# Rebalancing the adaLN block: second-half query sum and last layer-2 normalisation moved to the vector engine, modulation columns split in two, Pool and tensor queues reordered

A Trainium2 kernel in raw Bass, reviewed for correctness before it was run.

## The reference

~~~python
import numpy as np
import jax
import jax.numpy as jnp
def _softmax(x, axis=-1):
    return jax.nn.softmax(x, axis=axis)
def _gelu(x):
    return jax.nn.gelu(x, approximate=True)
def _silu(x):
    return jax.nn.silu(x)
def _sigmoid(x):
    return jax.nn.sigmoid(x)
def _layernorm(x, axis=-1, eps=1e-05):
    m = jnp.mean(x, axis=axis, keepdims=True)
    v = jnp.var(x, axis=axis, keepdims=True)
    return (x - m) / jnp.sqrt(v + eps)
def _scatter_add(tgt, idx, src, axis=0):
    return tgt.at[idx].add(src)
def _segment_sum(src, seg, n):
    return jax.ops.segment_sum(src, seg, n)
kernel_name = 'mk_adaln_d1_jaxref_r8_50d014'
def setup_inputs(seed: int=0):
    np.random.seed(seed)
    _w = jnp.asarray
    def _L0_attn_setup():
        import jax, jax.numpy as jnp
        import numpy as np
        ROPE_THETA = 10000.0
        def rope(t, rot_dim):
            S = t.shape[-2]
            half = rot_dim // 2
            inv_freq = 1.0 / ROPE_THETA ** (jnp.arange(0, rot_dim, 2, dtype=jnp.float32) / rot_dim)
            freqs = jnp.arange(S, dtype=jnp.float32)[:, None] * inv_freq[None, :]
            freqs = jnp.repeat(freqs, 2, axis=-1)
            cos, sin = (jnp.cos(freqs), jnp.sin(freqs))
            t_rot, t_pass = (t[..., :rot_dim], t[..., rot_dim:])
            x = t_rot.reshape(*t_rot.shape[:-1], half, 2)
            rh = jnp.stack([-x[..., 1], x[..., 0]], axis=-1).reshape(t_rot.shape)
            t_rot = t_rot * cos + rh * sin
            return jnp.concatenate([t_rot, t_pass], axis=-1)
        def feature_map(x):
            norm = jnp.sqrt(jnp.sum(x * x, axis=-1, keepdims=True))
            return x / jnp.maximum(norm, 1e-12)
        key = jax.random.key(seed)
        kx, kwi, kwo = jax.random.split(key, 3)
        B, S, D = (8, 512, 256)
        scale = 0.02
        return {'X': jax.random.normal(kx, (B, S, D), dtype=jnp.float32), 'W_in': jax.random.normal(kwi, (3 * D, D), dtype=jnp.float32) * scale, 'b_in': jnp.zeros((3 * D,), dtype=jnp.float32), 'W_out': jax.random.normal(kwo, (D, D), dtype=jnp.float32) * scale, 'b_out': jnp.zeros((D,), dtype=jnp.float32)}
    _L0_attn_in = _L0_attn_setup()
    def _L0_ffn_setup():
        import jax, jax.numpy as jnp
        import numpy as np
        EPS = 1e-08
        def _quantize(w):
            gamma = jnp.mean(jnp.abs(w))
            return jnp.clip(jnp.round(w / (gamma + EPS)), -1.0, 1.0)
        def _bitlinear(x, w):
            return jnp.matmul(x, _quantize(w).T)
        key = jax.random.key(seed)
        k1, k2, k3, k4 = jax.random.split(key, 4)
        d, h = (256, 704)
        x = jax.random.normal(k1, (4, 256, d), dtype=jnp.float32)
        w1 = jax.random.normal(k2, (h, d), dtype=jnp.float32)
        w2 = jax.random.normal(k3, (h, d), dtype=jnp.float32)
        w3 = jax.random.normal(k4, (d, h), dtype=jnp.float32)
        return {'x': x, 'w1': w1, 'w2': w2, 'w3': w3}
    _L0_ffn_in = _L0_ffn_setup()
    _L0_c = _w((lambda *s: np.random.randn(*s).astype(np.float32) * 0.05)(1, 256))
    _L0_wmod = _w((lambda *s: np.random.randn(*s).astype(np.float32) * 0.05)(256, 6 * 256) * 256 ** (-0.5))
    _d = {'L0_attn_X': _L0_attn_in['X'], 'L0_attn_W_in': _L0_attn_in['W_in'], 'L0_attn_b_in': _L0_attn_in['b_in'], 'L0_attn_W_out': _L0_attn_in['W_out'], 'L0_attn_b_out': _L0_attn_in['b_out'], 'L0_ffn_w1': _L0_ffn_in['w1'], 'L0_ffn_w2': _L0_ffn_in['w2'], 'L0_ffn_w3': _L0_ffn_in['w3'], 'L0_c': _L0_c, 'L0_wmod': _L0_wmod}
    _x0 = _d['L0_attn_X']
    _d['L0_attn_X'] = jax.random.normal(jax.random.fold_in(jax.random.key(seed), 1), (1, 1024, 256), dtype=_x0.dtype)
    del _x0
    return _d
def reference(L0_attn_X, L0_attn_W_in, L0_attn_b_in, L0_attn_W_out, L0_attn_b_out, L0_ffn_w1, L0_ffn_w2, L0_ffn_w3, L0_c, L0_wmod):
    def _L0_attn_ref(X, W_in, b_in, W_out, b_out):
        import jax, jax.numpy as jnp
        import numpy as np
        ROPE_THETA = 10000.0
        def rope(t, rot_dim):
            S = t.shape[-2]
            half = rot_dim // 2
            inv_freq = 1.0 / ROPE_THETA ** (jnp.arange(0, rot_dim, 2, dtype=jnp.float32) / rot_dim)
            freqs = jnp.arange(S, dtype=jnp.float32)[:, None] * inv_freq[None, :]
            freqs = jnp.repeat(freqs, 2, axis=-1)
            cos, sin = (jnp.cos(freqs), jnp.sin(freqs))
            t_rot, t_pass = (t[..., :rot_dim], t[..., rot_dim:])
            x = t_rot.reshape(*t_rot.shape[:-1], half, 2)
            rh = jnp.stack([-x[..., 1], x[..., 0]], axis=-1).reshape(t_rot.shape)
            t_rot = t_rot * cos + rh * sin
            return jnp.concatenate([t_rot, t_pass], axis=-1)
        def feature_map(x):
            norm = jnp.sqrt(jnp.sum(x * x, axis=-1, keepdims=True))
            return x / jnp.maximum(norm, 1e-12)
        D = X.shape[-1]
        QKV = jnp.einsum('bsd,ed->bse', X, W_in) + b_in
        Q, K, V = jnp.split(QKV, 3, axis=-1)
        rot_dim = D // 2
        Q = rope(Q, rot_dim)
        K = rope(K, rot_dim)
        A = jnp.sum(feature_map(K) * V, axis=-2)
        Y = A[:, None, :] * Q
        Y = jnp.einsum('bsd,ed->bse', Y, W_out) + b_out
        return Y + X
    def _L0_ffn_ref(x, w1, w2, w3):
        import jax, jax.numpy as jnp
        import numpy as np
        EPS = 1e-08
        def _quantize(w):
            gamma = jnp.mean(jnp.abs(w))
            return jnp.clip(jnp.round(w / (gamma + EPS)), -1.0, 1.0)
        def _bitlinear(x, w):
            return jnp.matmul(x, _quantize(w).T)
        x1 = _bitlinear(x, w1)
        x2 = _bitlinear(x, w2)
        hidden = jax.nn.sigmoid(x1) * x2
        return _bitlinear(hidden, w3)
    x = L0_attn_X
    mod = (_silu(L0_c) @ L0_wmod).reshape(L0_c.shape[0], 6, 1, -1)
    sa, ca, ga, sb, cb, gb = (mod[:, 0], mod[:, 1], mod[:, 2], mod[:, 3], mod[:, 4], mod[:, 5])
    ga = (2 * (ga >= 0) - 1) * jnp.maximum(jnp.abs(ga), 0.25)
    gb = (2 * (gb >= 0) - 1) * jnp.maximum(jnp.abs(gb), 0.25)
    h = _layernorm(x, axis=-1) * (1 + ca) + sa
    x = x + ga * _L0_attn_ref(h, L0_attn_W_in, L0_attn_b_in, L0_attn_W_out, L0_attn_b_out)
    h = _layernorm(x, axis=-1) * (1 + cb) + sb
    x = x + gb * _L0_ffn_ref(h, L0_ffn_w1, L0_ffn_w2, L0_ffn_w3)
    return x
_drawn_inputs = setup_inputs
def setup_inputs(seed=0):
    import zlib
    import numpy as np
    out = dict(_drawn_inputs(seed))
    spreads = {'L0_attn_b_in': (0.0, 0.1), 'L0_attn_b_out': (0.0, 0.1)}
    factors = {}
    for name, (base, spread) in spreads.items():
        noise = np.random.default_rng([zlib.crc32(name.encode()), seed]).standard_normal(out[name].shape)
        drawn = base * np.exp(spread * noise) if base else spread * noise
        out[name] = jnp.asarray(drawn.astype(out[name].dtype))
    for name, factor in factors.items():
        out[name] = (out[name] * factor).astype(out[name].dtype)
    return out
~~~

## The kernel before

This version passed the check below.

Parts that the change does not touch are left out, as marked.

~~~python
from contextlib import ExitStack
import numpy as np
import concourse.bass as bass
from concourse import mybir
F32 = mybir.dt.float32
F32R = mybir.dt.float32r
ALU = mybir.AluOpType
ACT = mybir.ActivationFunctionType
P = 128
S, D = 1024, 256
TILES = S // P
KC = D // P
ROT = D // 2
HALF = ROT // 2
HID = 704
FULL = HID // P
REST = HID - FULL * P
HC = FULL + 1
NH = 2
PAIRS = TILES // 2
N = S // NH
KEEP_WARM = 4
WARM_UP = 11
EPS = 1e-5
MIN_NORM = 1e-12
QUANT_EPS = 1e-8
MIN_GATE = 0.25
SA, CA, GA, SB, CB, GB = range(6)
def adaln_block(nc, x_in, w_in_t, b_in, b_q_cols, w_out_t, b_out_cols, w1_t, w2_t, w3_t, c_cols, wmod,
# ... lines 30 to 32 left out
    with ctx:
        def sb(name, shape, dt=F32):
            return ctx.enter_context(nc.sbuf_tensor(name, shape, dt))
        def early_sb(name, shape, dt=F32):
            return early.enter_context(nc.sbuf_tensor(name, shape, dt))
        def sem(name):
            return ctx.enter_context(nc.semaphore(name))
# ... lines 40 to 99 left out
        wa = early_sb("wa", [P, KC, D])
        qc = early_sb("qc", [P, 2, N])
        qx = early_sb("qx", [P, 2, N])
        q = early_sb("q", [P, KC, S])
        early.close()
# ... lines 105 to 108 left out
        bank = [ctx.enter_context(nc.psum_tensor(f"bank{i}", [P, 512], F32)) for i in range(8)]
# ... lines 110 to 112 left out
        q_bank = [(bank[2], bank[3]), (bank[4], bank[5])]
        y_bank = [bank[0], bank[1], bank[6], bank[2]]
        turn_bank = [[bank[i] for i in (0, 1, 2, 3)], [bank[i] for i in (3, 0, 1, 0)]]
        up_bank = [(bank[4], bank[5]), (bank[6], bank[7]), (bank[2], bank[3])]
        down_bank = [bank[i] for i in (0, 1, 4, 5, 6, 7, 2, 3)]
        x_loaded = [sem(f"x_loaded{i}") for i in range(3)]
        c_loaded, ident_loaded, bcol_loaded, brow_loaded = (
            sem("c_loaded"), sem("ident_loaded"), sem("bcol_loaded"), sem("brow_loaded"))
        wm_a_loaded, wm_ga_loaded, wm_b_loaded = sem("wm_a_loaded"), sem("wm_ga_loaded"), sem("wm_b_loaded")
        w_kv_loaded, w_q_loaded, w_out_loaded = sem("w_kv_loaded"), sem("w_q_loaded"), sem("w_out_loaded")
        ropek_loaded, ropeq_loaded = [sem("cosk_loaded"), sem("sink_loaded")], [sem("cosq_loaded"), sem("sinq_loaded")]
        ffn_loaded = [sem("w1_loaded"), sem("w2_loaded"), sem("w3_loaded")]
        out_stored = sem("out_stored")
        brow_zeroed, exponent_set, ones_set = sem("brow_zeroed"), sem("exponent_set"), sem("ones_set")
        sig_c_ready, silu_ready = sem("sig_c_ready"), sem("silu_ready")
        mod_summed, mod_a_ready, mod_ga_ready, mod_b_ready = (
            sem("mod_summed"), sem("mod_a_ready"), sem("mod_ga_ready"), sem("mod_b_ready"))
        gate_parts, gate_sized, gate_ready, shift_ready, rows_src_ready = (
            sem("gate_parts"), sem("gate_sized"), sem("gate_ready"), sem("shift_ready"), sem("rows_src_ready"))
        rows_spread, rows_ready = sem("rows_spread"), sem("rows_ready")
        stats_ready, aggr_ready, var_ready, rstd_ready, norm_ready = (
            sem("stats_ready"), sem("aggr_ready"), sem("var_ready"), sem("rstd_ready"), sem("norm_ready"))
        xn_ready, turned, hm_ready, hm_hi_ready, hm_lo_ready = (
            sem("xn_ready"), sem("turned"), sem("hm_ready"), sem("hm_hi_ready"), sem("hm_lo_ready"))
        w_hi_ready, w_lo_ready, brow_hi_ready, brow_lo_ready = (
            sem("w_hi_ready"), sem("w_lo_ready"), sem("brow_hi_ready"), sem("brow_lo_ready"))
        kv_done, kv_in_ready, squares_done = sem("kv_done"), sem("kv_in_ready"), sem("squares_done")
        rope_k_parts, rope_k_ready, kv_pass_ready, kv_rot_ready = (
            sem("rope_k_parts"), sem("rope_k_ready"), sem("kv_pass_ready"), sem("kv_rot_ready"))
        ssq_min_ready, rnorm_ready = sem("ssq_min_ready"), sem("rnorm_ready")
        a_summed, a_ready, wa_ready = sem("a_summed"), sem("a_ready"), sem("wa_ready")
        q_rot_done, q_pass_done, q_crossed, qc_ready, qs_ready, q_rot_ready, q_pass_ready = (
            sem("q_rot_done"), sem("q_pass_done"), sem("q_crossed"), sem("qc_ready"), sem("qs_ready"),
            sem("q_rot_ready"), sem("q_pass_ready"))
        res_scaled, res_added, res_ready, y_done, x1_ready = (
            sem("res_scaled"), sem("res_added"), sem("res_ready"), sem("y_done"), sem("x1_ready"))
        abs_done, gamma_summed, thr_ready, sign_ready = (
            sem("abs_done"), sem("gamma_summed"), sem("thr_ready"), sem("sign_ready"))
        w1_below_ready, w2_below_ready, w3_below_ready = (
            sem("w1_below_ready"), sem("w2_below_ready"), sem("w3_below_ready"))
        quant_ready = sem("quant_ready")
        up_done, sig_ready, hid_ready, hid_hi_ready, hid_lo_ready = (
            sem("up_done"), sem("sig_ready"), sem("hid_ready"), sem("hid_hi_ready"), sem("hid_lo_ready"))
        down_done, ffn_scaled, out_ready = sem("down_done"), sem("ffn_scaled"), sem("out_ready")
        ORDER = [(h, j) for h in range(NH) for j in range(HC)]
        def cols(h):
            return slice(h * N, (h + 1) * N)
        def pair_cols(i):
# ... lines 161 to 168 left out
        def _(sp):
# ... lines 170 to 176 left out
            sp.dma_start(x[:, 4:8, :], xv[:, 4:8, :]).then_inc(x_loaded[2], 16)
            sp.dma_start(wm[:, :, GA * D:SB * D], wmv[:, :, GA * D:SB * D]).then_inc(wm_ga_loaded, 16)
            sp.dma_start(w1[:, :, :], w1_t.rearrange("(k p) n -> p k n", p=P)).then_inc(ffn_loaded[0], 16)
            sp.dma_start(cosk[:, :, :], cos_tok.rearrange("(p t) d -> p t d", t=TILES)).then_inc(ropek_loaded[0], 16)
# ... lines 181 to 186 left out
            sp.dma_start(w_out[:, :, :], w_out_t.rearrange("(k p) n -> p k n", p=P)).then_inc(w_out_loaded, 16)
            sp.dma_start(wm[:, :, SB * D:], wmv[:, :, SB * D:]).then_inc(wm_b_loaded, 16)
            sp.dma_start(w3[:, 0:FULL, :], w3_t[0:FULL * P, :].rearrange("(k p) n -> p k n", p=P)
                         ).then_inc(ffn_loaded[2], 16)
# ... lines 191 to 199 left out
        def _(act):
# ... lines 201 to 209 left out
            act.dma_start(bo[:, :], b_out_cols).then_inc(bcol_loaded, 16)
            def modulate(layer, i):
                n = layer * PAIRS + i
                act.wait_ge(turned, n + 1)
                shift_c, scale_c = (SA, scale1) if layer == 0 else (SB, scale2)
                if layer == 1:
                    act.wait_ge(hm_lo_ready, PAIRS)
                for k in range(KC):
                    nc.scalar.activation(hm[:, k, pair_cols(i)], turn_bank[layer][i][:, k * 2 * P:(k + 1) * 2 * P],
                                         ACT.Identity, bias=mod[:, shift_c, k:k + 1], scale=scale_c[:, k:k + 1]
                                         ).then_inc(hm_ready, 1)
            def norm_apply(layer, i):
                src = (x, x1)[layer]
                act.wait_ge(norm_ready, layer * PAIRS + i + 1)
                if layer == 1:
                    act.wait_ge(res_scaled, i + 1)
                    act.wait_ge(xn_ready, TILES + 2 * i)
                for t in (2 * i, 2 * i + 1):
                    nc.scalar.activation(xn[:, t, :], src[:, t, :], ACT.Identity, bias=neg_mean_rstd[:, layer, t:t + 1],
                                         scale=rstd[:, layer, t:t + 1]).then_inc(xn_ready, 1)
            act.wait_ge(w_kv_loaded, 16)
            nc.scalar.activation(w_hi[:, :, 0:2 * D], w_in[:, :, 0:2 * D], ACT.Identity).then_inc(w_hi_ready, 1)
            act.wait_ge(brow_loaded, 32)
            nc.scalar.activation(brow_r[:, :], brow[:, :], ACT.Identity).then_inc(brow_hi_ready, 1)
            act.wait_ge(mod_a_ready, 2)
            modulate(0, 0)
            modulate(0, 1)
            def spread_rows(i, src, r):
                act.wait_ge(rows_spread, i)
                nc.scalar.activation(rows[:, r, :], src, ACT.Identity).then_inc(rows_ready, 1)
            def abs_sums(i):
                act.wait_ge(ffn_loaded[i], 48 if i == 2 else 16)
                if i < 2:
                    parts = [(slice(0, P), slice(0, KC))]
                else:
                    act.wait_ge(w_lo_ready, 2)
                    parts = [(slice(0, P), slice(0, FULL)), (slice(0, REST), slice(FULL, HC))]
                for m, (rows_, chunks) in enumerate(parts):
                    magnitudes = below(i) if i < 2 else w_in[:, :, :].rearrange("p k (h n) -> p (k h) n", n=D)
                    nc.scalar.activation(magnitudes[rows_, chunks, :], (w1, w2, w3)[i][rows_, chunks, :], ACT.Abs,
                                         accum_out=abs_sum[rows_, i + m:i + m + 1]).then_inc(abs_done, 1)
            abs_sums(0)
            norm_apply(0, 2)
            norm_apply(0, 3)
            modulate(0, 2)
            for t in range(TILES):
                act.wait_ge(kv_done, t + 1)
# ... lines 257 to 262 left out
                if t == 1:
                    modulate(0, 3)
                if t == 3:
                    for r in range(2):
# ... lines 267 to 271 left out
            def q_pass(h):
                act.wait_ge(q_pass_done, h + 1)
                act.wait_ge(bcol_loaded, 32)
                nc.scalar.activation(q[:, 1, cols(h)], q_bank[h][1][:, :], ACT.Identity, bias=bq[:, 1:2]
                                     ).then_inc(q_pass_ready, 1)
            def q_cross(h):
                act.wait_ge(q_rot_done, h + 1)
                act.wait_ge(bcol_loaded, 32)
                for a0, b0 in ((HALF, 0), (0, HALF)):
                    nc.scalar.activation(qx[b0:b0 + HALF, h, :], q_bank[h][0][a0:a0 + HALF, :], ACT.Identity,
                                         bias=bq[a0:a0 + HALF, 0:1]).then_inc(q_crossed, 1)
            q_cross(0)
            act.wait_ge(thr_ready, 4)
            act.wait_ge(abs_done, 2)
            nc.scalar.activation(below(1), w2[:, :, :], ACT.Sign, bias=nthr[:, 1:2], scale=-1.0).then_inc(sign_ready, 1)
# ... lines 287 to 291 left out
            abs_sums(2)
            norm_apply(1, 0)
            act.wait_ge(mod_b_ready, 2)
            modulate(1, 0)
            modulate(1, 1)
            spread_rows(3, misc[:, GB_ROW:GB_ROW + D], 3)
            norm_apply(1, 2)
            def hid_hi_part(n):
                h, j = ORDER[n]
                r = unit_rows(j)
                act.wait_ge(hid_ready, n + 1)
                nc.scalar.activation(hid_hi[r, j, cols(h)], hid[r, n % 3, :], ACT.Identity).then_inc(hid_hi_ready, 1)
            for n, (h, j) in enumerate(ORDER):
                r = unit_rows(j)
                act.wait_ge(up_done, n + 1)
                if n >= 3:
                    act.wait_ge(hid_ready, n - 2)
                nc.scalar.activation(sig[r, n % 3, :], up_bank[n % 3][0][r, :], ACT.Sigmoid).then_inc(sig_ready, 1)
                if n == 0:
                    norm_apply(1, 3)
                if n >= 1:
                    hid_hi_part(n - 1)
                if n in (1, 2):
                    modulate(1, n + 1)
            hid_hi_part(len(ORDER) - 1)
        @block.vector
        def _(dve):
            nc.vector.memset(brow[:, :], 0.0).then_inc(brow_zeroed, 1)
            def norm_stats(layer, i):
                src = (x, x1)[layer]
                n = layer * TILES + 2 * i
                for t in (2 * i, 2 * i + 1):
                    nc.vector.bn_stats(stats[:, layer, t, :], src[:, t, :]).then_inc(stats_ready, 1)
                for m, t in enumerate((2 * i, 2 * i + 1)):
                    dve.wait_ge(stats_ready, n + m + 1)
                    nc.vector.bn_aggr(meanvar[:, layer, t, :], stats[:, layer, t, :]).then_inc(aggr_ready, 1)
                dve.wait_ge(aggr_ready, n + 2)
                nc.vector.tensor_scalar(var_eps[:, layer, 2 * i:2 * i + 2], meanvar[:, layer, 2 * i:2 * i + 2, 1],
                                        EPS, None, ALU.add).then_inc(var_ready, 1)
                nc.vector.tensor_scalar(neg_mean[:, layer, 2 * i:2 * i + 2], meanvar[:, layer, 2 * i:2 * i + 2, 0],
                                        -1.0, None, ALU.mult).then_inc(var_ready, 1)
            def norm_apply(layer, i):
                dve.wait_ge(rstd_ready, layer * PAIRS + i + 1)
                if layer == 1:
# ... lines 336 to 348 left out
            def gate(n, v, r):
                g, s = mod[:, v, :], n
                nc.vector.tensor_scalar(gate_sign[:, s, :], g, 0.0, 2.0, ALU.is_ge, ALU.mult).then_inc(gate_parts, 1)
                nc.vector.tensor_scalar(gate_neg[:, s, :], g, -1.0, MIN_GATE, ALU.mult, ALU.max
# ... lines 353 to 356 left out
                nc.vector.scalar_tensor_tensor(rows_src[:, r, :], gate_sign[:, s, :], -1.0, gate_size[:, s, :],
                                               ALU.add, ALU.mult).then_inc(gate_ready, 1)
            def threshold(i):
                dve.wait_ge(gamma_summed, i + 1)
                for dst, sign in ((thr, 1), (nthr, -1)):
                    nc.vector.tensor_scalar(dst[:, i:i + 1], misc[:, G0 + i:G0 + i + 1], sign * 0.5 / (HID * D),
                                            sign * 0.5 * QUANT_EPS, ALU.mult, ALU.add).then_inc(thr_ready, 1)
            def misc_cols(v0, v1):
                return misc[:, MOD0 + v0 * KC:MOD0 + v1 * KC]
            dve.wait_ge(x_loaded[0], 16)
# ... lines 367 to 371 left out
            norm_stats(0, 1)
            dve.wait_ge(mod_summed, 1)
            nc.vector.tensor_scalar(scale1[:, :], misc_cols(CA, GA), 1.0, None, ALU.add).then_inc(mod_a_ready, 1)
            nc.vector.tensor_copy(mod[:, SA, :], misc_cols(SA, CA)).then_inc(mod_a_ready, 1)
            norm_apply(0, 1)
            split_hm(0, 0)
# ... lines 378 to 381 left out
            threshold(0)
            dve.wait_ge(mod_summed, 2)
            nc.vector.tensor_copy(mod[:, GA, :], misc_cols(GA, SB)).then_inc(mod_ga_ready, 1)
            dve.wait_ge(bcol_loaded, 32)
            dve.wait_ge(mod_a_ready, 2)
            nc.vector.tensor_tensor(shift[:, :], mod[:, SA, :], bo[:, :], ALU.add).then_inc(shift_ready, 1)
            dve.wait_ge(mod_ga_ready, 1)
            gate(0, GA, 2)
            dve.wait_ge(gate_ready, 1)
# ... lines 391 to 395 left out
            def quantise(i, k0, k1):
                w = (w1, w2, w3)[i]
                dst = w3q[:, k0:k1, :] if i == 2 else w12q[:, k0:k1, i * HID:(i + 1) * HID]
                dve.wait_ge(thr_ready, 2 * i + 2)
                dve.wait_ge((w1_below_ready, w2_below_ready, w3_below_ready)[i], 1)
                nc.vector.scalar_tensor_tensor(dst, w[:, k0:k1, :], thr[:, i:i + 1], below(i)[:, k0:k1, :],
# ... lines 402 to 446 left out
            def q_cos(h):
                dve.wait_ge(q_crossed, 2 * h + 2)
                nc.vector.scalar_tensor_tensor(qc[:, h, :], q_bank[h][0][:, :], bq[:, 0:1], cosq[:, cols(h)],
                                               ALU.add, ALU.mult).then_inc(qc_ready, 1)
            def q_sin(h):
                nc.vector.tensor_tensor(qx[:, h, :], qx[:, h, :], sinq[:, cols(h)], ALU.mult).then_inc(qs_ready, 1)
            for r in ropeq_loaded:
                dve.wait_ge(r, 16)
            q_cos(0)
            times_v(3)
            q_sin(0)
            dve.wait_ge(a_summed, PAIRS)
            nc.vector.tensor_copy(a[:, :], bank[6][:, 0:KC]).then_inc(a_ready, 1)
            dve.wait_ge(a_ready, 1)
            dve.wait_ge(w_out_loaded, 16)
            dve.wait_ge(rows_ready, 3)
            for k in range(KC):
                nc.vector.scalar_tensor_tensor(wa[:, k, :], w_out[:, k, :], a[:, k:k + 1], rows[:, 2, :],
                                               ALU.mult, ALU.mult).then_inc(wa_ready, 1)
            dve.wait_ge(mod_summed, 3)
            nc.vector.tensor_copy(mod[:, SB:, :].rearrange("p v k -> p (v k)"), misc_cols(SB, 6)
                                  ).then_inc(mod_b_ready, 1)
            nc.vector.tensor_scalar(scale2[:, :], misc_cols(CB, GB), 1.0, None, ALU.add).then_inc(mod_b_ready, 1)
            q_cos(1)
            q_sin(1)
            quantise(1, 0, 1)
            def add_y(i):
                dve.wait_ge(y_done, i + 1)
                dve.wait_ge(res_ready, i + 1)
                pair = x1[:, 2 * i:2 * i + 2, :].rearrange("p t d -> p (t d)")
                nc.vector.tensor_tensor(pair, y_bank[i][:, :], pair, ALU.add).then_inc(x1_ready, 1)
                dve.wait_ge(x1_ready, i + 1)
            add_y(0)
            norm_stats(1, 0)
            add_y(1)
            norm_stats(1, 1)
            dve.wait_ge(mod_b_ready, 1)
            gate(1, GB, 3)
            threshold(2)
            quantise(1, 1, 2)
            norm_apply(1, 1)
            split_hm(1, 0)
            add_y(2)
            norm_stats(1, 2)
            split_hm(1, 1)
            add_y(3)
            norm_stats(1, 3)
            def product(n):
                h, j = ORDER[n]
                first, second = up_bank[n % 3]
                r = unit_rows(j)
                dve.wait_ge(sig_ready, n + 1)
                if n >= 3:
                    dve.wait_ge(hid_lo_ready, n - 2)
                    dve.wait_ge(hid_hi_ready, n - 2)
                src = second[:, :] if j < FULL else first[REST:P, :]
                nc.vector.tensor_tensor(hid[r, n % 3, :], src, sig[r, n % 3, :], ALU.mult).then_inc(hid_ready, 1)
            def hid_lo_part(n):
                h, j = ORDER[n]
                r = unit_rows(j)
                dve.wait_ge(hid_hi_ready, n + 1)
                lo = hid_lo[:, j, cols(h)] if j < FULL else hid_hi[REST:P, FULL, cols(h)]
                nc.vector.tensor_tensor(lo, hid[r, n % 3, :], hid_hi[r, j, cols(h)].bitcast(F32),
                                        ALU.subtract).then_inc(hid_lo_ready, 1)
            for n in range(len(ORDER)):
                product(n)
                if n >= 1:
                    hid_lo_part(n - 1)
                if n in (1, 2):
                    split_hm(1, n + 1)
                if n == 6:
                    quantise(2, 0, HC)
            hid_lo_part(len(ORDER) - 1)
            dve.wait_ge(rows_ready, 4)
            for t in range(TILES):
                dve.wait_ge(down_done, t + 1)
                nc.vector.tensor_tensor(x[:, t, :], down_bank[t][:, 0:D], rows[:, 3, :], ALU.mult
                                        ).then_inc(ffn_scaled, 1)
                dve.wait_ge(ffn_scaled, t + 1)
                nc.vector.tensor_tensor(x[:, t, :], x[:, t, :], x1[:, t, :], ALU.add).then_inc(out_ready, 1)
        @block.gpsimd
        def _(pool):
            nc.gpsimd.memset(minus_half[:, :], -0.5).then_inc(exponent_set, 1)
            nc.gpsimd.memset(ones[:, :], 1.0).then_inc(ones_set, 1)
            nc.gpsimd.memset(ones_r[:, :].bitcast(F32), 1.0).then_inc(ones_set, 1)
            def inv_std(layer, i):
                pool.wait_ge(var_ready, 2 * (layer * PAIRS + i + 1))
                pair = slice(2 * i, 2 * i + 2)
                nc.gpsimd.tensor_tensor(rstd[:, layer, pair], var_eps[:, layer, pair], minus_half[:, :], ALU.pow
                                        ).then_inc(rstd_ready, 1)
                pool.wait_ge(rstd_ready, layer * PAIRS + i + 1)
                nc.gpsimd.tensor_tensor(neg_mean_rstd[:, layer, pair], neg_mean[:, layer, pair], rstd[:, layer, pair],
                                        ALU.mult).then_inc(norm_ready, 1)
            pool.wait_ge(exponent_set, 1)
            inv_std(0, 0)
            inv_std(0, 1)
            def w_lo_part(n, cs):
                pool.wait_ge(w_hi_ready, n)
                nc.gpsimd.tensor_tensor(w_lo[:, :, cs], w_in[:, :, cs], w_hi[:, :, cs].bitcast(F32), ALU.subtract
                                        ).then_inc(w_lo_ready, 1)
            w_lo_part(1, slice(0, 2 * D))
            pool.wait_ge(brow_hi_ready, 1)
            pool.wait_ge(w_lo_ready, 1)
            nc.gpsimd.tensor_tensor(brow_r[32:33, :], brow[32:33, :], brow_r[32:33, :].bitcast(F32), ALU.subtract
                                    ).then_inc(brow_lo_ready, 1)
            pool.wait_ge(brow_lo_ready, 1)
            inv_std(0, 2)
            inv_std(0, 3)
            def residual(i, *steps):
                ts = slice(2 * i, 2 * i + 2)
                def row(r):
                    return rows[:, r, :].unsqueeze(1).to_broadcast([P, 2, D])
                if 0 in steps:
                    if i == 0:
                        pool.wait_ge(rows_ready, 2)
                    pool.wait_ge(xn_ready, 2 * i + 2)
                    nc.gpsimd.tensor_tensor(x1[:, ts, :], xn[:, ts, :], row(0), ALU.mult).then_inc(res_scaled, 1)
                if 1 in steps:
                    pool.wait_ge(res_scaled, i + 1)
                    nc.gpsimd.tensor_tensor(x1[:, ts, :], x1[:, ts, :], x[:, ts, :], ALU.add).then_inc(res_added, 1)
                if 2 in steps:
                    pool.wait_ge(res_added, i + 1)
                    nc.gpsimd.tensor_tensor(x1[:, ts, :], x1[:, ts, :], row(1), ALU.add).then_inc(res_ready, 1)
            def rope_k_sum(i):
                s = slice(2 * i % 4, 2 * i % 4 + 2)
                pool.wait_ge(rope_k_parts, 3 * (i + 1))
                if i >= 2:
                    pool.wait_ge(kv_rot_ready, i - 1)
                nc.gpsimd.tensor_tensor(kr[:, s, :, :], kc[:, s, :, :], ks[:, s, :, :], ALU.add).then_inc(rope_k_ready, 1)
            def inv_norm(i):
                pool.wait_ge(ssq_min_ready, i + 1)
                nc.gpsimd.tensor_tensor(rnorm[:, 2 * i:2 * i + 2], ssq_min[:, 2 * i:2 * i + 2],
                                        minus_half[:, :], ALU.pow).then_inc(rnorm_ready, 1)
            def q_sum(h):
                pool.wait_ge(qc_ready, h + 1)
                pool.wait_ge(qs_ready, h + 1)
                nc.gpsimd.tensor_tensor(q[:, 0, cols(h)], qc[:, h, :], qx[:, h, :], ALU.add).then_inc(q_rot_ready, 1)
            def flags_below(i):
                pool.wait_ge(thr_ready, 2 * i + 2)
                nc.gpsimd.tensor_scalar(below(i), (w1, w2, w3)[i][:, :, :], nthr[:, i:i + 1], None, ALU.is_lt
                                        ).then_inc((w1_below_ready, w2_below_ready, w3_below_ready)[i], 1)
            pool.wait_ge(abs_done, 1)
            flags_below(0)
            rope_k_sum(0)
            inv_norm(0)
            w_lo_part(2, slice(2 * D, 3 * D))
            residual(0, 0)
            rope_k_sum(1)
            inv_norm(1)
            residual(0, 1)
            rope_k_sum(2)
            inv_norm(2)
            residual(0, 2)
            rope_k_sum(3)
            inv_norm(3)
            residual(1, 0, 1)
            q_sum(0)
            residual(1, 2)
            q_sum(1)
            residual(2, 0)
            inv_std(1, 0)
            residual(2, 1)
            inv_std(1, 1)
            residual(2, 2)
            residual(3, 0, 1, 2)
            inv_std(1, 2)
            inv_std(1, 3)
            pool.wait_ge(quant_ready, KC)
            flags_below(2)
        @block.tensor
        def _(pe):
            def mod_columns(v0, v1, signal=True):
                for m in range(v0 * KC, v1 * KC):
                    for k in range(KC):
                        last = nc.tensor.matmul(misc[:, MOD0 + m:MOD0 + m + 1], wm[:, k, m * P:(m + 1) * P],
                                                silu_c[:, k:k + 1], start=(k == 0), stop=(k == KC - 1))
                if signal:
                    last.then_inc(mod_summed, 1)
            def turn(layer, i, first=False):
                if first:
                    pe.wait_ge(ident_loaded, 16)
                pe.wait_ge(xn_ready, layer * TILES + 2 * i + 2)
                for k in range(KC):
                    for e in range(2):
                        at = (k * 2 + e) * P
                        last = nc.tensor.transpose(turn_bank[layer][i][:, at:at + P],
                                                   xn[:, 2 * i + e, k * P:(k + 1) * P], ident[:, :])
                last.then_inc(turned, 1)
            def kv_tiles(*tiles):
                def term(t, x_part, w_part, first=False):
                    for k in range(KC):
                        nc.tensor.matmul(kv_bank[t][:, :], x_part[:, k, t * P:(t + 1) * P], w_part[:, k, 0:2 * D],
                                         start=(first and k == 0), stop=False)
                for t in tiles:
                    if t in (2, 3):
# ... lines 642 to 645 left out
                    pe.wait_ge(w_hi_ready, 1)
                    term(t, hm_hi, w_hi, first=True)
                for t in tiles:
                    pe.wait_ge(hm_lo_ready, t // 2 + 1)
                    term(t, hm_lo, w_hi)
                for t in tiles:
                    pe.wait_ge(w_lo_ready, 1)
                    term(t, hm_hi, w_lo)
                    pe.wait_ge(brow_lo_ready, 1)
                    nc.tensor.matmul(kv_bank[t][:, :], ones_r[:, 0:P], brow_r[:, :], start=False, stop=True
                                     ).then_inc(kv_done, 1)
            def spread(dst, r):
                for k in range(KC):
                    last = nc.tensor.transpose(dst[:, k * P:(k + 1) * P],
                                               rows_src[:, r, k:k + 1].to_broadcast([P, P]), ident[:, :])
                return last
            def gamma(i):
                pe.wait_ge(abs_done, i + 1)
                if i > 0:
                    pe.wait_ge(thr_ready, 2 * i)
                g = misc[:, G0 + i:G0 + i + 1]
                if i < 2:
                    nc.tensor.matmul(g, ones[:, :], abs_sum[:, i:i + 1], start=True, stop=True).then_inc(gamma_summed, 1)
                else:
                    pe.wait_ge(abs_done, 4)
                    nc.tensor.matmul(g, ones[:, :], abs_sum[:, 2:3], start=True, stop=False)
                    nc.tensor.matmul(g, ones[0:REST, :], abs_sum[0:REST, 3:4], start=False, stop=True
                                     ).then_inc(gamma_summed, 1)
            def a_pair(i):
# ... lines 675 to 679 left out
                for t in (2 * i, 2 * i + 1):
                    for m in range(KC):
                        last = nc.tensor.matmul(bank[6][:, m:m + 1], kv[:, t, m * P:(m + 1) * P], rnorm[:, t:t + 1],
                                                start=(t == 0 and m == 0), stop=(t == TILES - 1 and m == KC - 1))
                last.then_inc(a_summed, 1)
            def keep_warm(dst, n):
                for _ in range(n):
                    nc.tensor.matmul(dst[:, :], ones_r[:, 0:P], ones_r[:, :], start=True, stop=True)
            pe.wait_ge(ones_set, 2)
            keep_warm(bank[6], WARM_UP)
            turn(0, 0, first=True)
            pe.wait_ge(silu_ready, 1)
            pe.wait_ge(wm_a_loaded, 16)
            mod_columns(SA, GA)
            keep_warm(bank[6], KEEP_WARM)
            turn(0, 1)
            kv_tiles(0, 1)
            pe.wait_ge(wm_ga_loaded, 16)
            pe.wait_ge(mod_a_ready, 2)
            mod_columns(GA, SB)
            gamma(0)
            turn(0, 2)
# ... lines 702 to 715 left out
            def q_part(h, m, done):
                cs = slice(2 * D + m * P, 2 * D + (m + 1) * P)
                terms = [(w_hi, hm_hi), (w_hi, hm_lo), (w_lo, hm_hi)]
                for i, (w, t) in enumerate(terms):
                    if i == 2:
                        pe.wait_ge(w_lo_ready, 2)
                    for k in range(KC):
                        last = nc.tensor.matmul(q_bank[h][m][:, :], w[:, k, cs], t[:, k, cols(h)],
                                                start=(i == 0 and k == 0), stop=(i == 2 and k == KC - 1))
                last.then_inc(done, 1)
            pe.wait_ge(w_hi_ready, 2)
            q_part(0, 0, q_rot_done)
            gamma(1)
            a_pair(2)
            pe.wait_ge(rows_ready, 3)
            q_part(0, 1, q_pass_done)
            pe.wait_ge(kv_in_ready, 6)
            q_part(1, 0, q_rot_done)
            pe.wait_ge(wm_b_loaded, 16)
            pe.wait_ge(thr_ready, 4)
            mod_columns(SB, GB, False)
            a_pair(3)
            mod_columns(GB, 6)
            q_part(1, 1, q_pass_done)
            def y_pair(i):
                if i < 2:
                    pe.wait_ge(kv_in_ready, TILES)
                if i == 3:
                    pe.wait_ge(qc_ready, 1)
                pe.wait_ge(q_rot_ready, i // 2 + 1)
                pe.wait_ge(q_pass_ready, i // 2 + 1)
                for e in range(2):
                    for k in range(KC):
                        t = 2 * i + e
                        last = nc.tensor.matmul(y_bank[i][:, e * D:(e + 1) * D], q[:, k, t * P:(t + 1) * P],
                                                wa[:, k, :], start=(k == 0), stop=(k == KC - 1))
                last.then_inc(y_done, 1)
            pe.wait_ge(wa_ready, KC)
            for i in range(3):
                y_pair(i)
            pe.wait_ge(mod_b_ready, 2)
            gamma(2)
            turn(1, 0)
            y_pair(3)
            pe.wait_ge(x1_ready, 1)
            turn(1, 1)
            pe.wait_ge(gate_ready, 2)
            pe.wait_ge(thr_ready, 6)
            spread(misc[:, GB_ROW:GB_ROW + D], 3).then_inc(rows_spread, 1)
            def up(n, cs):
                h, j = ORDER[n]
                if n >= 3:
                    pe.wait_ge(hid_ready, n - 2)
                if n == 2:
                    pe.wait_ge(x1_ready, 4)
                    pe.wait_ge(hm_ready, KC * (PAIRS + 1))
                c0 = (j * P, (FULL + 1 + j) * P)
                for m in range(2 if j < FULL else 1):
                    for i, t in enumerate((hm_hi, hm_lo)):
                        for k in range(KC):
                            last = nc.tensor.matmul(up_bank[n % 3][m][:, cs], w12q[:, k, c0[m]:c0[m] + P],
                                                    t[:, k, h * N + cs.start:h * N + cs.stop], start=(i == 0 and k == 0),
                                                    stop=(i == 1 and k == KC - 1))
                return last
            pe.wait_ge(quant_ready, 2 * KC)
            pe.wait_ge(hm_lo_ready, PAIRS + 1)
            pe.wait_ge(qc_ready, 2)
            up(0, slice(0, 2 * P))
            pe.wait_ge(rows_ready, 4)
# ... lines 785 to 802 left out
            for t in range(TILES):
# ... lines 804 to 809 left out
                for j in range(HC):
# ... lines 811 to 816 left out
                    if j < FULL:
                        pe.wait_ge(hid_lo_ready, n)
                        nc.tensor.matmul(down_bank[t][:, 0:D], hid_lo[:, j, t * P:(t + 1) * P], w3q[:, j, :],
                                         start=False, stop=False)
                last.then_inc(down_done, 1)
def rope_tables():
    inv_freq = (np.float32(1.0) / np.float32(10000.0) ** (np.arange(0, ROT, 2, dtype=np.float32) / np.float32(ROT)))
    freqs = np.arange(S, dtype=np.float32)[:, None] * inv_freq.astype(np.float32)[None, :]
    return np.cos(freqs).astype(np.float32), np.sin(freqs).astype(np.float32)
def kernel(**inputs):
# ... lines 827 to 855 left out
    args = [nc.dram_tensor(n, v.shape, mybir.dt.from_np(v.dtype), kind="ExternalInput").ap()
            for n, v in arrays.items()]
    out = nc.dram_tensor("out", (S, D), F32, kind="ExternalOutput").ap()
# ... lines 859 to 862 left out
~~~

## The change

The change shortens the critical path between attention and the feed-forward part. Shift and scale columns for the second norm are computed earlier and signalled on their own, while the gate columns are computed after the first three Y pairs. The vector engine takes the second half of the rotary query sum, so Pool can finish residuals and inverse deviations sooner; it also takes the last layer-2 normalisation from ScalarE. On ScalarE the first modulation is issued ahead of the bias-row rounding.

~~~diff
--- before.py
+++ after.py
@@ -124,10 +124,10 @@
         ffn_loaded = [sem("w1_loaded"), sem("w2_loaded"), sem("w3_loaded")]
         out_stored = sem("out_stored")
         brow_zeroed, exponent_set, ones_set = sem("brow_zeroed"), sem("exponent_set"), sem("ones_set")
         sig_c_ready, silu_ready = sem("sig_c_ready"), sem("silu_ready")
-        mod_summed, mod_a_ready, mod_ga_ready, mod_b_ready = (
-            sem("mod_summed"), sem("mod_a_ready"), sem("mod_ga_ready"), sem("mod_b_ready"))
+        mod_summed, mod_a_ready, mod_ga_ready, mod_b_ready, mod_gb_ready = (
+            sem("mod_summed"), sem("mod_a_ready"), sem("mod_ga_ready"), sem("mod_b_ready"), sem("mod_gb_ready"))
         gate_parts, gate_sized, gate_ready, shift_ready, rows_src_ready = (
             sem("gate_parts"), sem("gate_sized"), sem("gate_ready"), sem("shift_ready"), sem("rows_src_ready"))
         rows_spread, rows_ready = sem("rows_spread"), sem("rows_ready")
         stats_ready, aggr_ready, var_ready, rstd_ready, norm_ready = (
@@ -228,12 +228,12 @@
                     nc.scalar.activation(xn[:, t, :], src[:, t, :], ACT.Identity, bias=neg_mean_rstd[:, layer, t:t + 1],
                                          scale=rstd[:, layer, t:t + 1]).then_inc(xn_ready, 1)
             act.wait_ge(w_kv_loaded, 16)
             nc.scalar.activation(w_hi[:, :, 0:2 * D], w_in[:, :, 0:2 * D], ACT.Identity).then_inc(w_hi_ready, 1)
+            act.wait_ge(mod_a_ready, 2)
+            modulate(0, 0)
             act.wait_ge(brow_loaded, 32)
             nc.scalar.activation(brow_r[:, :], brow[:, :], ACT.Identity).then_inc(brow_hi_ready, 1)
-            act.wait_ge(mod_a_ready, 2)
-            modulate(0, 0)
             modulate(0, 1)
             def spread_rows(i, src, r):
                 act.wait_ge(rows_spread, i)
                 nc.scalar.activation(rows[:, r, :], src, ACT.Identity).then_inc(rows_ready, 1)
@@ -306,10 +306,8 @@
                 act.wait_ge(up_done, n + 1)
                 if n >= 3:
                     act.wait_ge(hid_ready, n - 2)
                 nc.scalar.activation(sig[r, n % 3, :], up_bank[n % 3][0][r, :], ACT.Sigmoid).then_inc(sig_ready, 1)
-                if n == 0:
-                    norm_apply(1, 3)
                 if n >= 1:
                     hid_hi_part(n - 1)
                 if n in (1, 2):
                     modulate(1, n + 1)
@@ -463,13 +461,15 @@
             for k in range(KC):
                 nc.vector.scalar_tensor_tensor(wa[:, k, :], w_out[:, k, :], a[:, k:k + 1], rows[:, 2, :],
                                                ALU.mult, ALU.mult).then_inc(wa_ready, 1)
             dve.wait_ge(mod_summed, 3)
-            nc.vector.tensor_copy(mod[:, SB:, :].rearrange("p v k -> p (v k)"), misc_cols(SB, 6)
-                                  ).then_inc(mod_b_ready, 1)
+            nc.vector.tensor_copy(mod[:, SB, :], misc_cols(SB, CB)).then_inc(mod_b_ready, 1)
             nc.vector.tensor_scalar(scale2[:, :], misc_cols(CB, GB), 1.0, None, ALU.add).then_inc(mod_b_ready, 1)
             q_cos(1)
             q_sin(1)
+            dve.wait_ge(qc_ready, 2)
+            dve.wait_ge(qs_ready, 2)
+            nc.vector.tensor_tensor(q[:, 0, cols(1)], qc[:, 1, :], qx[:, 1, :], ALU.add).then_inc(q_rot_ready, 1)
             quantise(1, 0, 1)
             def add_y(i):
                 dve.wait_ge(y_done, i + 1)
                 dve.wait_ge(res_ready, i + 1)
@@ -479,9 +479,11 @@
             add_y(0)
             norm_stats(1, 0)
             add_y(1)
             norm_stats(1, 1)
-            dve.wait_ge(mod_b_ready, 1)
+            dve.wait_ge(mod_summed, 4)
+            nc.vector.tensor_copy(mod[:, GB, :], misc_cols(GB, 6)).then_inc(mod_gb_ready, 1)
+            dve.wait_ge(mod_gb_ready, 1)
             gate(1, GB, 3)
             threshold(2)
             quantise(1, 1, 2)
             norm_apply(1, 1)
@@ -509,8 +511,10 @@
                 nc.vector.tensor_tensor(lo, hid[r, n % 3, :], hid_hi[r, j, cols(h)].bitcast(F32),
                                         ALU.subtract).then_inc(hid_lo_ready, 1)
             for n in range(len(ORDER)):
                 product(n)
+                if n == 0:
+                    norm_apply(1, 3)
                 if n >= 1:
                     hid_lo_part(n - 1)
                 if n in (1, 2):
                     split_hm(1, n + 1)
@@ -576,12 +580,8 @@
             def inv_norm(i):
                 pool.wait_ge(ssq_min_ready, i + 1)
                 nc.gpsimd.tensor_tensor(rnorm[:, 2 * i:2 * i + 2], ssq_min[:, 2 * i:2 * i + 2],
                                         minus_half[:, :], ALU.pow).then_inc(rnorm_ready, 1)
-            def q_sum(h):
-                pool.wait_ge(qc_ready, h + 1)
-                pool.wait_ge(qs_ready, h + 1)
-                nc.gpsimd.tensor_tensor(q[:, 0, cols(h)], qc[:, h, :], qx[:, h, :], ALU.add).then_inc(q_rot_ready, 1)
             def flags_below(i):
                 pool.wait_ge(thr_ready, 2 * i + 2)
                 nc.gpsimd.tensor_scalar(below(i), (w1, w2, w3)[i][:, :, :], nthr[:, i:i + 1], None, ALU.is_lt
                                         ).then_inc((w1_below_ready, w2_below_ready, w3_below_ready)[i], 1)
@@ -599,30 +599,29 @@
             residual(0, 2)
             rope_k_sum(3)
             inv_norm(3)
             residual(1, 0, 1)
-            q_sum(0)
+            pool.wait_ge(qc_ready, 1)
+            pool.wait_ge(qs_ready, 1)
+            nc.gpsimd.tensor_tensor(q[:, 0, cols(0)], qc[:, 0, :], qx[:, 0, :], ALU.add).then_inc(q_rot_ready, 1)
             residual(1, 2)
-            q_sum(1)
-            residual(2, 0)
+            residual(2, 0, 1, 2)
             inv_std(1, 0)
-            residual(2, 1)
+            residual(3, 0)
             inv_std(1, 1)
-            residual(2, 2)
-            residual(3, 0, 1, 2)
+            residual(3, 1, 2)
             inv_std(1, 2)
             inv_std(1, 3)
             pool.wait_ge(quant_ready, KC)
             flags_below(2)
         @block.tensor
         def _(pe):
-            def mod_columns(v0, v1, signal=True):
+            def mod_columns(v0, v1):
                 for m in range(v0 * KC, v1 * KC):
                     for k in range(KC):
                         last = nc.tensor.matmul(misc[:, MOD0 + m:MOD0 + m + 1], wm[:, k, m * P:(m + 1) * P],
                                                 silu_c[:, k:k + 1], start=(k == 0), stop=(k == KC - 1))
-                if signal:
-                    last.then_inc(mod_summed, 1)
+                last.then_inc(mod_summed, 1)
             def turn(layer, i, first=False):
                 if first:
                     pe.wait_ge(ident_loaded, 16)
                 pe.wait_ge(xn_ready, layer * TILES + 2 * i + 2)
@@ -728,15 +727,14 @@
             gamma(1)
             a_pair(2)
             pe.wait_ge(rows_ready, 3)
             q_part(0, 1, q_pass_done)
+            pe.wait_ge(wm_b_loaded, 16)
+            pe.wait_ge(thr_ready, 4)
+            mod_columns(SB, GB)
             pe.wait_ge(kv_in_ready, 6)
             q_part(1, 0, q_rot_done)
-            pe.wait_ge(wm_b_loaded, 16)
-            pe.wait_ge(thr_ready, 4)
-            mod_columns(SB, GB, False)
             a_pair(3)
-            mod_columns(GB, 6)
             q_part(1, 1, q_pass_done)
             def y_pair(i):
                 if i < 2:
                     pe.wait_ge(kv_in_ready, TILES)
@@ -753,8 +751,9 @@
             pe.wait_ge(wa_ready, KC)
             for i in range(3):
                 y_pair(i)
             pe.wait_ge(mod_b_ready, 2)
+            mod_columns(GB, 6)
             gamma(2)
             turn(1, 0)
             y_pair(3)
             pe.wait_ge(x1_ready, 1)
~~~

## The check

The check is the build for the chip, then a run in the instruction-level simulator with its race detector on. The run must end, and the outputs must be finite and agree with the reference within bounds. The ways it can end:

A. it passes
B. a data race: two accesses to the same memory (SBUF, PSUM or DRAM) that nothing orders, a PSUM bank conflict among them
C. a semaphore race: a wait that different increments can meet, or an increment or clear that is not ordered with a wait and can change what the wait sees
D. deadlock or hang: instructions wait on each other for ever, whether the build finds the cycle, the simulator stops, or the run times out
E. NaN or inf turns up in an output or on the way
F. wrong values: finite, but they differ from the reference by more than the check allows
G. a read of memory that was never written or still holds another tile's data, or an access out of bounds
H. the build refuses the kernel: no space, an operand or instruction that the hardware rules do not allow, or a check of the builder such as low-precision accumulation
I. the chip stops the program with an error

## The review, before the run

**q and `q_rot_ready` (least trust).** Both increments used to come from Pool's `q_sum`, in program order. Now Pool gives the increment for `q[:, 0, cols(0)]` and the vector engine the one for `q[:, 0, cols(1)]`. PE still tells them apart by count: `pe.wait_ge(q_rot_ready, i // 2 + 1)`, so 1 must mean half 0.

Does anything put Pool's increment first?
- After `q_sin(0)` the vector engine waits on `a_summed`, `a_ready`, `w_out_loaded`, `rows_ready` 3, `mod_summed` 3, `q_crossed` 4, `qc_ready` 2 and `qs_ready` 2.
- The last two are its own increments. The others come from DMA, PE and ScalarE, and no shown line on those paths waits for Pool's sum.
- Pool's nearest supply to that chain is `inv_norm(3)`, which feeds `a_pair(3)`. It comes before `residual(1, 0, 1)` and the sum.
- The first vector wait that implies Pool's sum is `res_ready` 2 in `add_y(1)`, which is too late.
- `qc` and `qx` are indexed by `h`, so there is no reuse dependency either.

The two increments are therefore unordered, and `y_pair(0)`'s wait for 1 can be met by the vector engine while half 0 is unwritten. Pool probably wins in time, so values may well be right, but the ordering is not proved. ScalarE's `norm_apply` guards the same situation with `act.wait_ge(xn_ready, TILES + 2 * i)`. The new sum has no `dve.wait_ge(q_rot_ready, 1)`.

**misc bank.** `mod_columns(GB, 6)` now follows `pe.wait_ge(mod_b_ready, 2)`, and `gamma(2)` follows it at once. The vector engine reads `misc_cols(GB, 6)` after `mod_summed` 4. `gamma(2)` writes `misc[:, G0 + 2]` after `abs_done` 4 and `thr_ready` 4 only.
- PE never waits for `mod_gb_ready`, so a PE write and a vector read of one bank are unordered.
- The columns differ, but the Trainium skill's PSUM page makes a collision a matter of bank and quadrant, not address.
- At the GA columns this was safe, because `threshold(0)` makes the copy follow `gamma(0)`. Here `threshold(2)` comes after the copy.

This is a second fault. It comes later: `gamma(2)` is behind `y_pair(2)`, which needs `q_rot_ready` 2, so both query increments have already happened.

**Safe by count or order**
- `mod_summed`: four increments (SA..GA, GA..SB, SB..GB, GB..6) against waits 1, 2, 3, 4.
- Early `mod_columns(SB, GB)`: `thr_ready` 4 and `rows_ready` 3 precede it. The reads for `mod[:, SB]` and `scale2` finish before PE's next misc write, through `mod_b_ready` 2.
- `mod_b_ready`: still two increments. The gate copy has its own semaphore, waited on before `gate(1, GB, 3)`.
- Sum on the vector engine: `qc_ready` 2 and `qs_ready` 2 cover its own producers.
- `norm_apply(1, 3)` on the vector engine: `rstd_ready` 8 comes from `inv_std(1, 3)`, fed by `norm_stats(1, 3)` earlier in the same queue. `x1_ready` 4 and `aggr_ready` have been waited on. The omitted layer-1 waits already serve pair 1 and should be generic in `i`.
- No cycle there: `product(0)` needs only `sig_ready` 1, and the old place also came after `up_done` 1.
- Pool: `res_scaled`, `res_added` and `res_ready` each still reach 4 in order. `residual(3, 0)` needs only `xn_ready` 8. `inv_std(1, 1)` needs `norm_stats(1, 1)`, which precedes `add_y(2)`. No cycle.
- ScalarE: `modulate(0, 0)` needs `turned` 1 and `mod_a_ready` 2, neither of which depends on `brow_r`. Pool's `inv_std(0, 2)` is only delayed.
- `mod[:, GB, :]` is written while ScalarE reads `mod[:, SB, ...]`: disjoint columns.
- Shapes and dtypes of the moved sum and normalisation are unchanged, and so is the arithmetic of the sum.

Chances: A 5, B 29, C 59, D 3, E 0, F 2, G 1, H 1, I 0.

Forecast: C.

## The result

The version failed with a semaphore race.

~~~text
SemaphoreRace: DVE (I-433) increments semaphore 169:q_rot_ready from 1 to 2 and is not ordered after PE (I-973)'s wait for it >= 1, which can be met by Pool (I-696) (incremented it to 1) and also by this update: on hardware the wait may pass after either.
~~~

## The repair

A later version passed the same check. Against the failing version:

~~~diff
--- before.py
+++ after.py
@@ -137,19 +137,19 @@
         w_hi_ready, w_lo_ready, brow_hi_ready, brow_lo_ready = (
             sem("w_hi_ready"), sem("w_lo_ready"), sem("brow_hi_ready"), sem("brow_lo_ready"))
         kv_done, kv_in_ready, squares_done = sem("kv_done"), sem("kv_in_ready"), sem("squares_done")
         rope_k_parts, rope_k_ready, kv_pass_ready, kv_rot_ready = (
             sem("rope_k_parts"), sem("rope_k_ready"), sem("kv_pass_ready"), sem("kv_rot_ready"))
         ssq_min_ready, rnorm_ready = sem("ssq_min_ready"), sem("rnorm_ready")
         a_summed, a_ready, wa_ready = sem("a_summed"), sem("a_ready"), sem("wa_ready")
         q_rot_done, q_pass_done, q_crossed, qc_ready, qs_ready, q_rot_ready, q_pass_ready = (
             sem("q_rot_done"), sem("q_pass_done"), sem("q_crossed"), sem("qc_ready"), sem("qs_ready"),
-            sem("q_rot_ready"), sem("q_pass_ready"))
+            [sem("q_rot_ready0"), sem("q_rot_ready1")], sem("q_pass_ready"))
         res_scaled, res_added, res_ready, y_done, x1_ready = (
             sem("res_scaled"), sem("res_added"), sem("res_ready"), sem("y_done"), sem("x1_ready"))
         abs_done, gamma_summed, thr_ready, sign_ready = (
             sem("abs_done"), sem("gamma_summed"), sem("thr_ready"), sem("sign_ready"))
         w1_below_ready, w2_below_ready, w3_below_ready = (
             sem("w1_below_ready"), sem("w2_below_ready"), sem("w3_below_ready"))
         quant_ready = sem("quant_ready")
         up_done, sig_ready, hid_ready, hid_hi_ready, hid_lo_ready = (
             sem("up_done"), sem("sig_ready"), sem("hid_ready"), sem("hid_hi_ready"), sem("hid_lo_ready"))
@@ -462,19 +462,19 @@
                 nc.vector.scalar_tensor_tensor(wa[:, k, :], w_out[:, k, :], a[:, k:k + 1], rows[:, 2, :],
                                                ALU.mult, ALU.mult).then_inc(wa_ready, 1)
             dve.wait_ge(mod_summed, 3)
             nc.vector.tensor_copy(mod[:, SB, :], misc_cols(SB, CB)).then_inc(mod_b_ready, 1)
             nc.vector.tensor_scalar(scale2[:, :], misc_cols(CB, GB), 1.0, None, ALU.add).then_inc(mod_b_ready, 1)
             q_cos(1)
             q_sin(1)
             dve.wait_ge(qc_ready, 2)
             dve.wait_ge(qs_ready, 2)
-            nc.vector.tensor_tensor(q[:, 0, cols(1)], qc[:, 1, :], qx[:, 1, :], ALU.add).then_inc(q_rot_ready, 1)
+            nc.vector.tensor_tensor(q[:, 0, cols(1)], qc[:, 1, :], qx[:, 1, :], ALU.add).then_inc(q_rot_ready[1], 1)
             quantise(1, 0, 1)
             def add_y(i):
                 dve.wait_ge(y_done, i + 1)
                 dve.wait_ge(res_ready, i + 1)
                 pair = x1[:, 2 * i:2 * i + 2, :].rearrange("p t d -> p (t d)")
                 nc.vector.tensor_tensor(pair, y_bank[i][:, :], pair, ALU.add).then_inc(x1_ready, 1)
                 dve.wait_ge(x1_ready, i + 1)
             add_y(0)
             norm_stats(1, 0)
@@ -596,19 +596,19 @@
             residual(0, 1)
             rope_k_sum(2)
             inv_norm(2)
             residual(0, 2)
             rope_k_sum(3)
             inv_norm(3)
             residual(1, 0, 1)
             pool.wait_ge(qc_ready, 1)
             pool.wait_ge(qs_ready, 1)
-            nc.gpsimd.tensor_tensor(q[:, 0, cols(0)], qc[:, 0, :], qx[:, 0, :], ALU.add).then_inc(q_rot_ready, 1)
+            nc.gpsimd.tensor_tensor(q[:, 0, cols(0)], qc[:, 0, :], qx[:, 0, :], ALU.add).then_inc(q_rot_ready[0], 1)
             residual(1, 2)
             residual(2, 0, 1, 2)
             inv_std(1, 0)
             residual(3, 0)
             inv_std(1, 1)
             residual(3, 1, 2)
             inv_std(1, 2)
             inv_std(1, 3)
             pool.wait_ge(quant_ready, KC)
@@ -734,32 +734,32 @@
             pe.wait_ge(kv_in_ready, 6)
             q_part(1, 0, q_rot_done)
             a_pair(3)
             q_part(1, 1, q_pass_done)
             def y_pair(i):
                 if i < 2:
                     pe.wait_ge(kv_in_ready, TILES)
                 if i == 3:
                     pe.wait_ge(qc_ready, 1)
-                pe.wait_ge(q_rot_ready, i // 2 + 1)
+                pe.wait_ge(q_rot_ready[i // 2], 1)
                 pe.wait_ge(q_pass_ready, i // 2 + 1)
                 for e in range(2):
                     for k in range(KC):
                         t = 2 * i + e
                         last = nc.tensor.matmul(y_bank[i][:, e * D:(e + 1) * D], q[:, k, t * P:(t + 1) * P],
                                                 wa[:, k, :], start=(k == 0), stop=(k == KC - 1))
                 last.then_inc(y_done, 1)
             pe.wait_ge(wa_ready, KC)
             for i in range(3):
                 y_pair(i)
             pe.wait_ge(mod_b_ready, 2)
+            gamma(2)
             mod_columns(GB, 6)
-            gamma(2)
             turn(1, 0)
             y_pair(3)
             pe.wait_ge(x1_ready, 1)
             turn(1, 1)
             pe.wait_ge(gate_ready, 2)
             pe.wait_ge(thr_ready, 6)
             spread(misc[:, GB_ROW:GB_ROW + D], 3).then_inc(rows_spread, 1)
             def up(n, cs):
                 h, j = ORDER[n]
~~~

## Which parts matter

Each of these was run through the same check:

- only the part of the repair at lines 755 to 756 (from `mod_columns(GB, 6)`) of the failing version: failed with a semaphore race, as before
- the repair without its part at lines 755 to 756 (from `mod_columns(GB, 6)`) of the failing version: failed with a data race ("PsumBankConflict: PSUM bank conflict (core 0): DVE READ(bank7) and the earlier PE WRITE(bank7) both use PSUM bank 7, partitions 0-31, and nothing orders them: the earlier instruction is PE instruction #172 and engine DVE is only synchronized with PE instructions through #171. Two engines may not access one 2048-byte PSUM bank within the same 32-partition quadrant at the same time, reads included and whether or not their bytes overlap (here partitions 0-127 on PE and 0-127 on DVE): the bank is one single-ported RAM per partition and the hardware does not ")

## Why

**The fault.** The change split the two increments of `q_rot_ready` between two engines. Pool now adds `q[:, 0, cols(0)]` and the vector engine adds `q[:, 0, cols(1)]`, each with `.then_inc(q_rot_ready, 1)`. PE still tells the halves apart by count: `pe.wait_ge(q_rot_ready, i // 2 + 1)` waits for 1 at pairs 0 and 1, and for 2 at pairs 2 and 3. A count of 1 means half 0 only if Pool's increment always comes first.

**Why nothing makes it first.** In the version before, both increments came from Pool, `q_sum(0)` ahead of `q_sum(1)`, so the first could only be half 0. Now the vector engine reaches its sum after `a_summed`, `w_out_loaded`, `rows_ready`, `mod_summed` 3, `q_crossed` 4 and its own `qc_ready` and `qs_ready`. None of the shown lines behind these counts waits for Pool's sum.

PE can already be standing at the wait in `y_pair(0)` when the vector engine makes its sum: `wa_ready`, which PE waits for first, is raised before `q_cos(1)`. `q_part(1, 0, q_rot_done)`, which supplies the vector engine's last input, stands before it in PE's queue. The first wait that would put the vector engine behind Pool's sum is `dve.wait_ge(res_ready, i + 1)` in `add_y(1)`, after its increment.

**The message.** In the simulated order Pool did come first ("incremented it to 1") and the vector engine took the count from 1 to 2. The tool objects that the second update could also have met a wait for 1. That wait belongs to pair 0 or pair 1; the message does not say which.

**What removes it.** The repair makes `q_rot_ready` a list of two semaphores. Pool increments `q_rot_ready[0]`, the vector engine `q_rot_ready[1]`, and PE waits with `pe.wait_ge(q_rot_ready[i // 2], 1)`. Each wait now has exactly one producer, so this is a cure and not a silencing.

**The second fault.** Swapping `gamma(2)` and `mod_columns(GB, 6)` has nothing to do with the semaphore. With the swap alone the semaphore race stayed. With the repair but without the swap, the check failed with a PSUM conflict on bank 7 between a vector read and a PE write.

The code fits that message. `mod_summed` 4 covers PE only through the last matmul of `mod_columns(GB, 6)`. `gamma(2)` came next, and nothing ordered its write to `misc` against the vector engine's copy of `misc_cols(GB, 6)`. With `gamma(2)` first, the same wait covers it too. PE's next shown write to `misc` is `spread`, which waits for `gate_ready` 2 and `thr_ready` 6, both after the copy. So the full repair needs both parts.

**Not settled.** No run shows the vector engine overtaking Pool, or wrong values. That PE instruction #172 is the matmul of `gamma(2)`, and that `misc` is bank 7, are inferences, because the line defining `misc` is left out. A smaller candidate for the semaphore race, `dve.wait_ge(q_rot_ready, 1)` ahead of the vector engine's sum, is not run. It would make the vector engine wait for Pool.

## On a chip

Yes, it could do harm: if Pool falls behind, PE can pass the wait on the vector engine's increment and multiply `q[:, 0, cols(0)]` before it is written, giving wrong sums for pair 0, and for pair 1 if Pool is later still, with no error from the semaphore. This rests on the code and on the Trainium skill's page "Trainium Architecture — The Big Picture", which says the engines run in parallel and synchronise only through semaphores. How often the order would flip is not shown; in the simulated run Pool came first.

## The review in hindsight

The review forecast C and named the cause. The deciding step was to ask what still puts Pool's increment first once two engines raise one counter. It then listed every shown wait between `q_sin(0)` and the vector engine's sum and found that the first one implying Pool's sum, `res_ready` 2 in `add_y(1)`, comes too late.

It also expected Pool to win in time, so that values might be right. The message agrees: Pool "incremented it to 1" before the vector engine's update.

The second suspicion, `gamma(2)` against the copy of `misc_cols(GB, 6)`, was confirmed by the run that left out the swap. The review placed it after the first fault because `y_pair(2)` needs both query increments, and the failing version did stop on the semaphore. The runs show no real flaw in its reasoning. One slip changes nothing: `a_ready` is also the vector engine's own increment, though the review counts it among those from DMA, PE and ScalarE.

## What to carry to other kernels

When work moves from one engine to another, look at every semaphore it increments. If a consumer reads from a partial count which piece of work is done, two engines' equal increments (1 each, here) must be ordered with each other, or each needs its own semaphore, as in the repair that passed. When a matmul group moves to a new place in PE's queue, find the next PE write to the same PSUM bank and the wait that holds it behind the other engine's read. Disjoint columns do not help: the bank-conflict message says the rule holds "whether or not their bytes overlap".
